# Expert phase: a small GpSimd instruction and its scratch tile placed between the arrival of the table entries and the indirect row gathers

A Trainium2 kernel in raw Bass, reviewed for correctness before it was run.

## The reference

~~~python
import numpy as np
import jax
import jax.numpy as jnp
def _softmax(x, axis=-1):
    return jax.nn.softmax(x, axis=axis)
def _gelu(x):
    return jax.nn.gelu(x, approximate=True)
def _silu(x):
    return jax.nn.silu(x)
def _sigmoid(x):
    return jax.nn.sigmoid(x)
def _layernorm(x, axis=-1, eps=1e-05):
    m = jnp.mean(x, axis=axis, keepdims=True)
    v = jnp.var(x, axis=axis, keepdims=True)
    return (x - m) / jnp.sqrt(v + eps)
def _scatter_add(tgt, idx, src, axis=0):
    return tgt.at[idx].add(src)
def _segment_sum(src, seg, n):
    return jax.ops.segment_sum(src, seg, n)
kernel_name = 'mk_audio_tower_d1_tok_audfeat2048_r4_b63ad5'
def setup_inputs(seed: int=0):
    np.random.seed(seed)
    _w = jnp.asarray
    def _rec_inputs():
        import jax
        import jax.numpy as jnp
        _rk = jax.random.key(seed)
        x = -0.000392918 + 0.999932 * jax.random.normal(jax.random.fold_in(_rk, 1), (128, 375, 64), jnp.float32)
        return x
    x = _rec_inputs()
    def _L0_tok_setup():
        import jax, jax.numpy as jnp
        import numpy as np
        TIN = 16
        FEAT = 64
        IN_DIM = TIN * FEAT
        HDIM = 512
        EPS = 1e-06
        def layer_norm(x, gamma, beta, eps):
            mu = jnp.mean(x, axis=-1, keepdims=True)
            var = jnp.mean(jnp.square(x - mu), axis=-1, keepdims=True)
            return (x - mu) * jax.lax.rsqrt(var + eps) * gamma + beta
        key = jax.random.key(seed)
        ks = jax.random.split(key, 4)
        x = jax.random.normal(ks[0], (64, 1024, FEAT), dtype=jnp.float32)
        W = jax.random.normal(ks[1], (IN_DIM, HDIM), dtype=jnp.float32) / np.sqrt(IN_DIM)
        b = jnp.zeros((HDIM,), dtype=jnp.float32)
        g1 = jnp.ones((IN_DIM,), dtype=jnp.float32)
        b1 = jnp.zeros((IN_DIM,), dtype=jnp.float32)
        g2 = jnp.ones((HDIM,), dtype=jnp.float32)
        b2 = jnp.zeros((HDIM,), dtype=jnp.float32)
        return {'x': x, 'W': W, 'b': b, 'g1': g1, 'b1': b1, 'g2': g2, 'b2': b2}
    _L0_tok_all = _L0_tok_setup()
    _L0_tok_in = {k: v for k, v in _L0_tok_all.items() if k in ('W', 'b', 'g1', 'b1', 'g2', 'b2')}
    del _L0_tok_all
    def _L0_attn_setup():
        import jax, jax.numpy as jnp
        import numpy as np
        EPS = 1e-06
        N_REP = 4
        def _qk_norm(a):
            a32 = a.astype(jnp.float32)
            var = jnp.mean(jnp.square(a32), axis=-1, keepdims=True)
            return (a32 * jax.lax.rsqrt(var + EPS)).astype(a.dtype)
        key = jax.random.key(seed)
        ks = jax.random.split(key, 5)
        B, Tq, C, H, D, Hkv = (2, 512, 512, 16, 128, 4)
        s = 0.02
        return {'x_q': jax.random.normal(ks[0], (B, Tq, C), dtype=jnp.float32), 'Wq': jax.random.normal(ks[1], (C, H, D), dtype=jnp.float32) * s, 'Wk': jax.random.normal(ks[2], (C, Hkv, D), dtype=jnp.float32) * s, 'Wv': jax.random.normal(ks[3], (C, Hkv, D), dtype=jnp.float32) * s, 'Wo': jax.random.normal(ks[4], (H * D, C), dtype=jnp.float32) * s}
    _L0_attn_all = _L0_attn_setup()
    _L0_attn_in = {k: v for k, v in _L0_attn_all.items() if k in ('Wq', 'Wk', 'Wv', 'Wo')}
    del _L0_attn_all
    def _L0_ffn_setup():
        import jax, jax.numpy as jnp
        import numpy as np
        BS, SLEN, DIM, HID, E, TOPK = (4, 512, 512, 448, 8, 2)
        key = jax.random.key(seed)
        ks = jax.random.split(key, 9)
        s = 0.02
        return {'x': jax.random.normal(ks[0], (BS, SLEN, DIM), jnp.float32), 'gate_w': jax.random.normal(ks[1], (DIM, E), jnp.float32) * s, 'w1': jax.random.normal(ks[2], (E, DIM, HID), jnp.float32) * s, 'w2': jax.random.normal(ks[3], (E, HID, DIM), jnp.float32) * s, 'w3': jax.random.normal(ks[4], (E, DIM, HID), jnp.float32) * s, 'sw1': jax.random.normal(ks[5], (DIM, HID), jnp.float32) * s, 'sw2': jax.random.normal(ks[6], (HID, DIM), jnp.float32) * s, 'sw3': jax.random.normal(ks[7], (DIM, HID), jnp.float32) * s, 'expert_bias': jnp.zeros((E,), jnp.float32)}
    _L0_ffn_all = _L0_ffn_setup()
    _L0_ffn_in = {k: v for k, v in _L0_ffn_all.items() if k in ('gate_w', 'w1', 'w2', 'w3', 'sw1', 'sw2', 'sw3', 'expert_bias')}
    del _L0_ffn_all
    return {'x': x, 'L0_tok_W': _L0_tok_in['W'], 'L0_tok_b': _L0_tok_in['b'], 'L0_tok_g1': _L0_tok_in['g1'], 'L0_tok_b1': _L0_tok_in['b1'], 'L0_tok_g2': _L0_tok_in['g2'], 'L0_tok_b2': _L0_tok_in['b2'], 'L0_attn_Wq': _L0_attn_in['Wq'], 'L0_attn_Wk': _L0_attn_in['Wk'], 'L0_attn_Wv': _L0_attn_in['Wv'], 'L0_attn_Wo': _L0_attn_in['Wo'], 'L0_ffn_gate_w': _L0_ffn_in['gate_w'], 'L0_ffn_w1': _L0_ffn_in['w1'], 'L0_ffn_w2': _L0_ffn_in['w2'], 'L0_ffn_w3': _L0_ffn_in['w3'], 'L0_ffn_sw1': _L0_ffn_in['sw1'], 'L0_ffn_sw2': _L0_ffn_in['sw2'], 'L0_ffn_sw3': _L0_ffn_in['sw3'], 'L0_ffn_expert_bias': _L0_ffn_in['expert_bias']}
def reference(x, L0_tok_W, L0_tok_b, L0_tok_g1, L0_tok_b1, L0_tok_g2, L0_tok_b2, L0_attn_Wq, L0_attn_Wk, L0_attn_Wv, L0_attn_Wo, L0_ffn_gate_w, L0_ffn_w1, L0_ffn_w2, L0_ffn_w3, L0_ffn_sw1, L0_ffn_sw2, L0_ffn_sw3, L0_ffn_expert_bias):
    import jax
    import jax.numpy as jnp
    def _L0_tok_ref(x, W, b, g1, b1, g2, b2):
        import jax, jax.numpy as jnp
        import numpy as np
        TIN = 16
        FEAT = 64
        IN_DIM = TIN * FEAT
        HDIM = 512
        EPS = 1e-06
        def layer_norm(x, gamma, beta, eps):
            mu = jnp.mean(x, axis=-1, keepdims=True)
            var = jnp.mean(jnp.square(x - mu), axis=-1, keepdims=True)
            return (x - mu) * jax.lax.rsqrt(var + eps) * gamma + beta
        bsz, T, F = x.shape
        n_patch = T // TIN
        x = x[:, :n_patch * TIN, :].reshape(bsz, n_patch, TIN * F)
        x = layer_norm(x, g1, b1, EPS)
        x = jnp.einsum('bpd,dh->bph', x, W) + b
        return layer_norm(x, g2, b2, EPS)
    def _L0_attn_ref(x_q, Wq, Wk, Wv, Wo):
        import jax, jax.numpy as jnp
        import numpy as np
        EPS = 1e-06
        N_REP = 4
        def _qk_norm(a):
            a32 = a.astype(jnp.float32)
            var = jnp.mean(jnp.square(a32), axis=-1, keepdims=True)
            return (a32 * jax.lax.rsqrt(var + EPS)).astype(a.dtype)
        B, Tq, C = x_q.shape
        D = Wq.shape[-1]
        q = jnp.einsum('btc,chd->bthd', x_q, Wq)
        k = jnp.einsum('btc,chd->bthd', x_q, Wk)
        v = jnp.einsum('btc,chd->bthd', x_q, Wv)
        q = _qk_norm(q)
        k = _qk_norm(k)
        k = jnp.repeat(k, N_REP, axis=2)
        v = jnp.repeat(v, N_REP, axis=2)
        scale = jnp.asarray(1.0 / np.sqrt(D), dtype=q.dtype)
        logits = jnp.einsum('bqhd,bkhd->bhqk', q, k) * scale
        attn = jax.nn.softmax(logits, axis=-1)
        out = jnp.einsum('bhqk,bkhd->bqhd', attn, v)
        out = out.reshape(B, Tq, -1)
        return out @ Wo
    def _L0_ffn_ref(x, gate_w, w1, w2, w3, sw1, sw2, sw3, expert_bias):
        import jax, jax.numpy as jnp
        import numpy as np
        BS, SLEN, DIM, HID, E, TOPK = (4, 512, 512, 448, 8, 2)
        bs, slen, dim = x.shape
        T = bs * slen
        xf = x.reshape(T, dim)
        scores = jax.nn.softmax((xf @ gate_w).astype(jnp.float32), axis=-1)
        _, sel = jax.lax.top_k(scores + expert_bias[None, :], TOPK)
        top_scores = jnp.take_along_axis(scores, sel, axis=1)
        flat_sel = sel.reshape(-1)
        counts = jnp.bincount(flat_sel, length=E).astype(jnp.int32)
        order = jnp.argsort(flat_sel, stable=True)
        top_scores_sorted = top_scores.reshape(-1)[order]
        token_idx = order // TOPK
        routed_in = xf[token_idx] * top_scores_sorted[:, None]
        h = jax.nn.silu(jax.lax.ragged_dot(routed_in, w1, counts)) * jax.lax.ragged_dot(routed_in, w3, counts)
        routed_out = jax.lax.ragged_dot(h, w2, counts)
        out = jax.nn.silu(xf @ sw1) * (xf @ sw3) @ sw2
        out = out.at[token_idx].add(routed_out)
        return out.reshape(bs, slen, dim)
    h = _L0_tok_ref(x, L0_tok_W, L0_tok_b, L0_tok_g1, L0_tok_b1, L0_tok_g2, L0_tok_b2)
    h = h + _L0_attn_ref(_layernorm(h, axis=-1), L0_attn_Wq, L0_attn_Wk, L0_attn_Wv, L0_attn_Wo)
    h = h + _L0_ffn_ref(_layernorm(h, axis=-1), L0_ffn_gate_w, L0_ffn_w1, L0_ffn_w2, L0_ffn_w3, L0_ffn_sw1, L0_ffn_sw2, L0_ffn_sw3, L0_ffn_expert_bias)
    return h
_drawn_inputs = setup_inputs
def setup_inputs(seed=0):
    import zlib
    import numpy as np
    out = dict(_drawn_inputs(seed))
    spreads = {'L0_tok_b': (0.0, 0.1),
     'L0_tok_g1': (1.0, 0.2),
     'L0_tok_b1': (0.0, 0.1),
     'L0_tok_g2': (1.0, 0.2),
     'L0_tok_b2': (0.0, 0.1),
     'L0_ffn_expert_bias': (0.0, 0.8)}
    factors = {'L0_ffn_gate_w': 8.0,
     'L0_ffn_w1': 8.0,
     'L0_ffn_w2': 8.0,
     'L0_ffn_w3': 8.0,
     'L0_ffn_sw1': 8.0,
     'L0_ffn_sw2': 8.0,
     'L0_ffn_sw3': 8.0}
    for name, (base, spread) in spreads.items():
        noise = np.random.default_rng([zlib.crc32(name.encode()), seed]).standard_normal(out[name].shape)
        drawn = base * np.exp(spread * noise) if base else spread * noise
        out[name] = jnp.asarray(drawn.astype(out[name].dtype))
    for name, factor in factors.items():
        out[name] = (out[name] * factor).astype(out[name].dtype)
    return out
~~~

## The kernel before

This version passed the check below.

Parts that the change does not touch are left out, as marked.

~~~python
from contextlib import ExitStack
import numpy as np
import concourse.bass as bass
from concourse import mybir
ALU = mybir.AluOpType
ACT = mybir.ActivationFunctionType
AX = mybir.AxisListType
F32 = mybir.dt.float32
F32R = mybir.dt.float32r
U32 = mybir.dt.uint32
P = 128
BATCH, FRAMES, FEAT, TIN = 128, 375, 64, 16
NPATCH = FRAMES // TIN
IN_DIM = TIN * FEAT
DIM = 512
TOK = BATCH * NPATCH
WSEQ = 16
WT = WSEQ * NPATCH
WIN = TOK // WT
ROWS = [128, 128, WT - 256]
TPW = len(ROWS)
KC = DIM // P
XC = IN_DIM // P
EPS_TOK = 1e-6
EPS_LN = 1e-5
# ... lines 26 to 34 left out
TPU = 2 * TPW
UNITS = WIN // 2
# ... lines 37 to 59 left out
def tokenise(nc, x, W, b, g1, b1, g2, b2, ident, h_sb, normed_t):
    with ExitStack() as ctx:
        def sb(name, shape, dt=F32):
            return ctx.enter_context(nc.sbuf_tensor(name, shape, dt))
        def sem(name):
            return ctx.enter_context(nc.semaphore(name))
# ... lines 66 to 74 left out
        bias_row = sb("bias_row", [P, DIM])
        turnstile = sb("turnstile", [P, 1])
        minus_half = sb("minus_half", [P, 1])
        xin = sb("xin", [P, 3, IN_DIM])
# ... lines 79 to 87 left out
        xt_ps = ctx.enter_context(nc.psum_tensor("xt_ps", [P, 4, KC, P], F32))
        acc = ctx.enter_context(nc.psum_tensor("acc", [P, 2, DIM], F32))
        ht_ps = ctx.enter_context(nc.psum_tensor("ht_ps", [P, 2, KC, P], F32))
# ... lines 91 to 243 left out
        def _(dve):
# ... lines 245 to 248 left out
            for c in range(XC):
                dve.tensor_scalar(w_raw[:, c, :], w_raw[:, c, :], g1_col[:, c:c + 1], None, ALU.mult)\
                    .then_inc(w_scaled, 1)
            dve.wait_ge(w_scaled, XC)
# ... lines 253 to 255 left out
            def statistics(n, at, source, eps):
                i, R = at[1] % 3, rows_of(at[1])
                halves = source.shape[-1] // DIM
                dve.memset(turnstile[:], 0.0)
                for k in range(halves):
                    dve.bn_stats(st[n][0:R, i, k, :], source[:, k * DIM:k * DIM + DIM]).then_inc(stats_done[n], 1)
                dve.wait_ge(stats_done[n], halves * (number(at) + 1))
                dve.memset(turnstile[:], 0.0)
                dve.bn_aggr(mv[n][0:R, i, :], st[n][0:R, i, 0:halves, :].rearrange("p a b -> p (a b)"))\
                    .then_inc(mv_done[n], 1)
# ... lines 266 to 268 left out
            def step(u, i):
                if at := back(u, i, XHAT):
                    k, R = at[1] % 3, rows_of(at[1])
                    dve.wait_ge(rstd_ready[0], number(at) + 1)
                    dve.tensor_scalar(xin[0:R, k, :], xin[0:R, k, :], mv[0][0:R, k, 0:1], rstd[0][0:R, k:k + 1],
                                      ALU.subtract, ALU.mult).then_inc(xhat_ready, 1)
                if at := back(u, i, XHAT + 1):
                    k, R = at[1] % 2, rows_of(at[1])
# ... lines 277 to 294 left out
                if at := back(u, i, LN2):
# ... lines 296 to 298 left out
                    dve.scalar_tensor_tensor(proj[0:R, k, :], proj[0:R, k, :], mv[1][0:R, s, 0:1], g2_row[0:R, :],
                                             ALU.subtract, ALU.mult).then_inc(centred, 1)
                    dve.wait_ge(centred, number(at) + 1)
                    dve.scalar_tensor_tensor(h, proj[0:R, k, :], rstd[1][0:R, s:s + 1], b2_row[0:R, :],
                                             ALU.mult, ALU.add).then_inc(h_ready, 1)
                    dve.wait_ge(h_ready, number(at) + 1)
                    statistics(2, at, h, EPS_LN)
                if at := back(u, i, LN3):
                    k, s, R = at[1] % 2, at[1] % 3, rows_of(at[1])
                    dve.wait_ge(rstd_ready[2], number(at) + 1)
                    dve.tensor_scalar(norm3[0:R, k, :], h_sb[0:R, number(at), :], mv[2][0:R, s, 0:1],
                                      rstd[2][0:R, s:s + 1], ALU.subtract, ALU.mult).then_inc(norm3_ready, 1)
                if at := back(u, i, HT):
                    k, R = at[1], rows_of(at[1])
# ... lines 313 to 316 left out
HEADS, KV_HEADS, HD = 16, 4, 128
REP = HEADS // KV_HEADS
GSEQ = 4
GT = GSEQ * NPATCH
GPW = WSEQ // GSEQ
QW = REP * HD
WCOLS = QW + 2 * HD + DIM
WPART = WCOLS // 2
EPS_QK = 1e-6
MASKED = -16384.0
BF16 = mybir.dt.bfloat16
TURNS = KV_HEADS * WIN // 2
TURNS_HEAD = WIN // 2
def attend(nc, Wq, Wk, Wv, Wo, ident, h_sb, normed_t):
    with ExitStack() as ctx:
        def sb(name, shape, dt=F32):
            return ctx.enter_context(nc.sbuf_tensor(name, shape, dt))
        def sem(name):
            return ctx.enter_context(nc.semaphore(name))
# ... lines 336 to 358 left out
        kv_ps = ctx.enter_context(nc.psum_tensor("kv_ps", [P, GPW, 2 * HD], F32))
        proj_ps = ctx.enter_context(nc.psum_tensor("proj_ps", [P, 2, DIM], F32))
        turn_ps = ctx.enter_context(nc.psum_tensor("turn_ps", [P, 2, DIM], F32))
        o_ps = ctx.enter_context(nc.psum_tensor("o_ps", [P, DIM], F32))
        den_ps = ctx.enter_context(nc.psum_tensor("den_ps", [P, DIM], F32))
# ... lines 364 to 394 left out
        K = GPW - 1
# ... lines 396 to 441 left out
        def _(pool):
# ... lines 443 to 454 left out
            def step(front, rear):
                if front:
                    for s in range(4):
                        R = GT if s == K else ROWS[s]
# ... lines 459 to 463 left out
        def _(act):
# ... lines 465 to 467 left out
            def step(front, rear):
# ... lines 469 to 504 left out
                def turned_high(s):
# ... lines 506 to 510 left out
                    else:
                        R = ROWS[s]
# ... lines 513 to 549 left out
        def _(pe):
# ... lines 551 to 558 left out
            def step(front, rear):
# ... lines 560 to 586 left out
                def turn(s):
                    R = GT if s == K else ROWS[s]
# ... lines 589 to 627 left out
                def output(j):
                    R = ROWS[j]
# ... lines 630 to 689 left out
        def _(dve):
# ... lines 691 to 695 left out
            def step(front, rear):
# ... lines 697 to 701 left out
                def sums(s):
                    R = GT if s == K else ROWS[s]
# ... lines 704 to 706 left out
                    dve.wait_ge(summed, 4 * f + s + 1)
                    dve.tensor_scalar(var[0:R, s, :], ssq[0:R, s, :], 1.0 / HD, EPS_QK, ALU.mult, ALU.add)\
                        .then_inc(var_ready, 1)
                def normalise(s):
                    R = GT if s == K else ROWS[s]
# ... lines 712 to 716 left out
                    dve.tensor_tensor(normed[0:R, s % 2, :].rearrange("p (h d) -> p h d", h=REP), raw,
                                      rs[0:R, s, :].unsqueeze(2).broadcast_to([R, REP, HD]), ALU.mult)\
                        .then_inc(normalised, 1)
                def values_low():
# ... lines 721 to 728 left out
                def divide(g):
                    dve.wait_ge(pv_done, 4 * r + g + 1)
                    dve.wait_ge(rden_taken, 4 * r + g + 1)
                    if g or not first_step(rear):
                        dve.wait_ge(o_lo_done, 4 * r + g)
                    dve.tensor_tensor(o_norm[:], o_ps[:, 0:REP * GT], rden[:], ALU.mult).then_inc(o_norm_ready, 1)
                def out_low(g):
                    dve.wait_ge(o_hi_done, 4 * r + g + 1)
# ... lines 737 to 739 left out
                def turned_low(s):
# ... lines 741 to 744 left out
                    else:
                        R = ROWS[s]
# ... lines 747 to 750 left out
                def add(j):
                    R = ROWS[j]
# ... lines 753 to 815 left out
EXPERTS, HID = 8, 448
MC = 4
HC = HID // MC
TILES = WIN * TPW
SLOTS = 256
BLOCKS = (2 * TOK + EXPERTS * (SLOTS - 1)) // SLOTS
LIMITS = -(-TOK // SLOTS)
def route_and_share(nc, gate_w, bias, sw1, sw2, sw3, ident, h_sb, normed_t, rows, table, slots, expert_of):
    with ExitStack() as ctx:
        def sb(name, shape, dt=F32):
            return ctx.enter_context(nc.sbuf_tensor(name, shape, dt))
        def sem(name):
            return ctx.enter_context(nc.semaphore(name))
# ... lines 829 to 836 left out
        rstd = sb("frstd", [P, 3])
        turnstile = sb("fturnstile", [P, 1])
        norm = sb("norm", [P, 3, DIM])
        ht = sb("fht", [P, 3, 2, KC, P], F32R)
# ... lines 841 to 877 left out
        ht_ps = ctx.enter_context(nc.psum_tensor("fht_ps", [P, 2, KC, P], F32))
        gu_ps = ctx.enter_context(nc.psum_tensor("gu_ps", [P, 2, 2, DIM], F32))
        y_ps = ctx.enter_context(nc.psum_tensor("y_ps", [P, 2, DIM], F32))
# ... lines 881 to 917 left out
        NORM, LOW, LOGITS = 1, 2, 3
# ... lines 919 to 953 left out
        def _(pool):
# ... lines 955 to 988 left out
            for n in range(TILES):
                R = ROWS[n % TPW]
# ... lines 991 to 1029 left out
        def _(pe):
# ... lines 1031 to 1067 left out
            def window(u, i):
# ... lines 1069 to 1085 left out
                for j in range(TPW):
                    R = ROWS[j]
                    slot = (TPW * i + j) % 2
                    if not (known and TPW * n + j < 2):
                        pe.wait_ge(h_added, TPW * n + j - 1)
                    for c in range(MC):
                        if j == 0:
                            pe.wait_ge(hid_lo_done, MC * n + c + 1)
                        tok = slice(j * P, j * P + R)
                        h, hl = hid_hi[:, c, tok], hid_lo[:, c, tok]
                        for q, (lhs, rhs) in enumerate(((h, w2_hi), (hl, w2_hi), (h, w2_lo))):
                            mm = pe.matmul(y_ps[0:R, slot, :], lhs, rhs[:, c, :], start=c == 0 and q == 0,
                                           stop=c == MC - 1 and q == 2)
                    mm.then_inc(y_done, 1)
            run_steps(pe, WIN // 2, 2, 0, window)
        @block.vector
        def _(dve):
            dve.wait_ge(gate_hi_done, 1)
            dve.tensor_tensor(gate_lo[:], gate[:], gate_hi[:].bitcast(F32), ALU.subtract).then_inc(gate_ready, 1)
            dve.wait_ge(consts, 6)
            def step(u, i):
                if at := back(u, i, 0):
                    k, R = at[1] % 3, rows_of(at[1])
                    h = h_sb[0:R, bass.ds(number(at), 1), :].rearrange("p a n -> p (a n)")
                    dve.bn_stats(st[0:R, k, :], h).then_inc(stats_done, 1)
                    dve.wait_ge(stats_done, number(at) + 1)
                    dve.memset(turnstile[:], 0.0)
                    dve.bn_aggr(mv[0:R, k, :], st[0:R, k, :]).then_inc(mv_done, 1)
                    dve.wait_ge(mv_done, number(at) + 1)
                    dve.tensor_scalar(ve[0:R, k:k + 1], mv[0:R, k, 1:2], EPS_LN, None, ALU.add).then_inc(var_ready, 1)
                if at := back(u, i, NORM):
                    k, R = at[1] % 3, rows_of(at[1])
                    h = h_sb[0:R, bass.ds(number(at), 1), :].rearrange("p a n -> p (a n)")
                    if not first(at, 3):
                        dve.wait_ge(rows_stored[k], 16 * (at[0] * 2 + at[1] // 3))
                        dve.wait_ge(ht_done, number(at) - 2)
                    dve.wait_ge(rstd_ready, number(at) + 1)
                    dve.tensor_scalar(norm[0:R, k, :], h, mv[0:R, k, 0:1], rstd[0:R, k:k + 1], ALU.subtract,
                                      ALU.mult).then_inc(norm_ready, 1)
                if at := back(u, i, LOW):
                    k, R = at[1], rows_of(at[1])
                    dve.wait_ge(ht_hi_done, number(at) + 1)
                    dve.tensor_tensor(ht[:, k % 3, 1, :, 0:R], ht_ps[:, k % 2, :, 0:R],
                                      ht[:, k % 3, 0, :, 0:R].bitcast(F32), ALU.subtract).then_inc(ht_lo_done, 1)
                if at := back(u, i, LOGITS):
                    k, R = at[1], rows_of(at[1])
                    dve.wait_ge(gate_done, number(at) + 1)
                    dve.tensor_copy(logits[0:R, bass.ds(number(at), 1), :].rearrange("p a e -> p (a e)"),
                                    y_ps[0:R, k % 2, 0:EXPERTS]).then_inc(logits_ready, 1)
            tile_steps(dve, LOGITS, step)
            dve.wait_ge(logits_ready, TILES)
            dve.wait_ge(consts_in, 32)
            dve.wait_ge(consts, 14 + EXPERTS + LIMITS + BLOCKS)
            done = 0
            def over_experts(a):
                return a.unsqueeze(2).broadcast_to(grid)
            def over_tiles(a):
                return a.unsqueeze(1).broadcast_to(grid)
            def then(instruction):
                nonlocal done
                done += 1
                instruction.then_inc(routed, 1)
                dve.wait_ge(routed, done)
            then(dve.tensor_reduce(best[:], logits[:], AX.X, ALU.max))
            dve.tensor_tensor(work[:], logits[:], over_experts(best[:]), ALU.subtract).then_inc(centred, 1)
            dve.wait_ge(exp_done, 1)
            then(dve.tensor_reduce(best[:], scores[:], AX.X, ALU.add))
            then(dve.reciprocal(slot_f[:], best[:]))
            then(dve.tensor_tensor(scores[:], scores[:], over_experts(slot_f[:]), ALU.mult))
            then(dve.tensor_tensor(work[:], scores[:], over_tiles(bias_row[:]), ALU.add))
            for k in range(2):
                then(dve.tensor_reduce(best[:], work[:], AX.X, ALU.max))
                then(dve.tensor_tensor(key[:], work[:], over_experts(best[:]), ALU.is_equal))
                then(dve.tensor_tensor(key[:], key[:], over_tiles(falling[:]), ALU.mult))
                then(dve.tensor_reduce(best[:], key[:], AX.X, ALU.max))
                then(dve.tensor_tensor(chosen[k][:], key[:], over_experts(best[:]), ALU.is_equal))
                if k == 0:
                    then(dve.scalar_tensor_tensor(work[:], chosen[0][:], -3e38, work[:], ALU.mult, ALU.add))
                then(dve.tensor_tensor(chosen[k][:], chosen[k][:], over_experts(valid[:]), ALU.mult))
            then(dve.tensor_tensor(key[:], chosen[0][:], chosen[1][:], ALU.add))
            dve.tensor_copy(both[:], key[:]).then_inc(counts_ready, 1)
            then(dve.tensor_reduce(counts[:], key[:].rearrange("p t e -> p e t"), AX.X, ALU.add))
            dve.tensor_copy(per_row[:], counts[:]).then_inc(counts_ready, 1)
            for k in range(2):
                then(dve.tensor_tensor(work[:], chosen[k][:], scores[:], ALU.mult))
                then(dve.tensor_reduce(payload[:, :, k, 1].bitcast(F32), work[:], AX.X, ALU.add))
            dve.wait_ge(ranks_done, 1)
            dve.wait_ge(counts_done, 1)
            then(dve.tensor_copy(counts[:], gu_ps[:, 0, 1, 0:EXPERTS]))
            wide = [P, EXPERTS, LIMITS]
            then(dve.tensor_tensor(over[:], counts[:].unsqueeze(2).broadcast_to(wide),
                                   limits[:].unsqueeze(1).broadcast_to(wide), ALU.is_gt))
            then(dve.tensor_reduce(blocks[:], over[:], AX.X, ALU.add))
            then(dve.tensor_copy(upto[:], blocks[:]))
            for n in range(1, EXPERTS):
                then(dve.tensor_tensor(upto[:, n:n + 1], upto[:, n - 1:n], blocks[:, n:n + 1], ALU.add))
            then(dve.tensor_tensor(start[:], upto[:], blocks[:], ALU.subtract))
            then(dve.tensor_scalar(start[:], start[:], float(SLOTS), None, ALU.mult))
            then(dve.tensor_tensor(rank[:], gu_ps[:, 0, 0, 0:TILES * EXPERTS].rearrange("p (t e) -> p t e", e=EXPERTS),
                                   over_tiles(start[:]), ALU.add))
            for k in range(2):
                then(dve.tensor_tensor(work[:], chosen[k][:], rank[:], ALU.mult))
                then(dve.tensor_reduce(slot_f[:], work[:], AX.X, ALU.add))
                dve.tensor_copy(slots[:, k, :], slot_f[:]).then_inc(slots_ready, 1)
                dve.wait_ge(slots_ready, k + 1)
            wide = [P, BLOCKS, EXPERTS]
            then(dve.tensor_tensor(passed[:], block_no[:].unsqueeze(2).broadcast_to(wide),
                                   upto[:].unsqueeze(1).broadcast_to(wide), ALU.is_ge))
            then(dve.tensor_reduce(expert_f[:], passed[:], AX.X, ALU.add))
            dve.tensor_scalar(expert_of[:], expert_f[0:1, :], float(EXPERTS - 1), None, ALU.min).then_inc(slots_ready, 1)
            dve.tensor_scalar(turnstile[:], turnstile[:], 1.0, None, ALU.mult).then_inc(slots_ready, 1)
            dve.wait_ge(w_hi_done, 2)
            dve.tensor_tensor(w13_lo[:].rearrange("p k c n -> p (k c n)"), raw[:],
                              w13_hi[:].rearrange("p k c n -> p (k c n)").bitcast(F32), ALU.subtract)\
                .then_inc(w_lo_done, 1)
            dve.tensor_tensor(w2_lo[:], raw2[:], w2_hi[:].bitcast(F32), ALU.subtract).then_inc(w_lo_done, 1)
            def window(u, i):
                n, known = u * 2 + i, isinstance(u, int)
                def low(m):
                    dve.wait_ge(hid_hi_done, MC * n + m + 1)
                    dve.tensor_tensor(hid_lo[:, m, :], hidden[:, m % 2, :], hid_hi[:, m, :].bitcast(F32), ALU.subtract)\
                        .then_inc(hid_lo_done, 1)
                for m in range(MC):
                    dve.wait_ge(silu_done, MC * n + m + 1)
                    dve.tensor_tensor(hidden[:, m % 2, :], gu_ps[0:HC, m % 2, 1, 0:WT], gated[:, m % 2, :], ALU.mult)\
                        .then_inc(hidden_ready, 1)
                    low(m)
                for j in range(TPW):
                    R = ROWS[j]
                    tile = h_sb[0:R, bass.ds(n * TPW + j, 1), :].rearrange("p a n -> p (a n)")
                    dve.wait_ge(y_done, TPW * n + j + 1)
                    dve.tensor_tensor(tile, y_ps[0:R, (TPW * i + j) % 2, :], tile, ALU.add).then_inc(h_added, 1)
            run_steps(dve, WIN // 2, 2, 0, window)
def run_experts(nc, w1, w2, w3, ident, rows, table, expert_of, routed_out):
    with ExitStack() as ctx:
        def sb(name, shape, dt=F32):
            return ctx.enter_context(nc.sbuf_tensor(name, shape, dt))
        def sem(name):
            return ctx.enter_context(nc.semaphore(name))
        HALVES = SLOTS // P
        raw = sb("eraw", [P, KC, 2, HID])
        raw2 = sb("eraw2", [HC, MC, DIM])
        w13_hi = sb("ew13_hi", [P, 2, KC, 2, HID], F32R)
        w13_lo = sb("ew13_lo", [P, 2, KC, 2, HID], F32R)
        w2_hi = sb("ew2_hi", [HC, 2, MC, DIM], F32R)
        w2_lo = sb("ew2_lo", [HC, 2, MC, DIM], F32R)
        entry = sb("entry", [P, 2, HALVES, 2], U32)
        gathered = sb("gathered", [P, 2, HALVES, DIM])
        xt_hi = sb("ext_hi", [P, KC, SLOTS], F32R)
        xt_lo = sb("ext_lo", [P, KC, SLOTS], F32R)
        gated = sb("egated", [HC, 2, SLOTS])
        hidden = sb("ehidden", [HC, 2, SLOTS])
        hid_hi = sb("ehid_hi", [HC, MC, SLOTS], F32R)
        hid_lo = sb("ehid_lo", [HC, MC, SLOTS], F32R)
        y = sb("y", [P, HALVES, DIM])
        xt_ps = ctx.enter_context(nc.psum_tensor("ext_ps", [P, HALVES, KC, P], F32))
        gu_ps = ctx.enter_context(nc.psum_tensor("egu_ps", [P, MC, 2, SLOTS], F32))
        y_ps = ctx.enter_context(nc.psum_tensor("ey_ps", [P, HALVES, DIM], F32))
        w_in = [sem(f"ew_in{c}") for c in range(KC)]
        w_hi_done = sem("ew_hi_done")
        w_lo_done = sem("ew_lo_done")
        entry_in = sem("entry_in")
        gathered_in = [sem(f"gathered_in{k}") for k in range(2)]
        scaled = sem("scaled")
        turned = sem("eturned")
        turned_hi = sem("eturned_hi")
        turned_lo = sem("eturned_lo")
        gu_done = sem("egu_done")
        silu_done = sem("esilu_done")
        hidden_ready = sem("ehidden_ready")
        hid_hi_done = sem("ehid_hi_done")
        hid_lo_done = sem("ehid_lo_done")
        y_done = sem("ey_done")
        y_taken = sem("y_taken")
        y_stored = [sem(f"y_stored{k}") for k in range(HALVES)]
        BTURNS = BLOCKS // 2
        assert BLOCKS % 2 == 0
        def steps(eng, step):
            def both(u, i):
                step(earlier(u, i, 0, BTURNS, 2), earlier(u, i, 1, BTURNS, 2))
            run_steps(eng, BTURNS, 2, 1, both)
        def count(at):
            return at[0] * 2 + at[1]
        def is_first(at, n=1):
            return isinstance(at[0], int) and count(at) < n
        block = ctx.enter_context(nc.Block())
        @block.sync
        def _(sp):
            def step(front, rear):
                if front:
                    f = count(front)
                    e = sp.value_load(expert_of[0:1, bass.ds(f, 1)], min_val=0, max_val=EXPERTS - 1)
                    for c in range(KC):
                        if not is_first(front):
                            sp.wait_ge(w_lo_done, KC * (f - 1) + c + 1)
                        for k, w in enumerate((w1, w3)):
                            sp.dma_start(raw[:, c, k, :], w[bass.ds(e, 1), c * P:c * P + P, :]
                                         .rearrange("a p n -> (a p) n")).then_inc(w_in[c], 16)
                        sp.dma_start(raw2[:, c, :], w2[bass.ds(e, 1), c * HC:c * HC + HC, :]
                                     .rearrange("a p n -> (a p) n")).then_inc(w_in[c], 16)
            steps(sp, step)
        @block.gpsimd
        def _(pool):
            def step(front, rear):
                if front:
                    (u, i), f = front, count(front)
                    if not is_first(front, 2):
                        pool.wait_ge(turned, HALVES * (f - 1))
                    pool.dma_start(entry[:, i], table[bass.ds(f * SLOTS, SLOTS), :]
                                   .rearrange("(h p) w -> p h w", p=P)).then_inc(entry_in, 16)
                    pool.wait_ge(entry_in, 16 * (f + 1))
                    for half in range(HALVES):
                        pool.indirect_dma_start(out=gathered[:, i, half, :], out_offset=None, in_=rows[:, :],
                                                in_offset=bass.IndirectOffsetOnAxis(ap=entry[:, i, half, 0:1], axis=0))\
                            .then_inc(gathered_in[i], 16)
            steps(pool, step)
        @block.scalar
        def _(act):
            def step(front, rear):
                f, r = front and count(front), rear and count(rear)
                def weights(c):
                    i = front[1]
                    act.wait_ge(w_in[c], 48 * (f + 1))
                    if c == 0 and not is_first(front, 2):
                        act.wait_ge(y_done, HALVES * (f - 1))
                    act.copy(w13_hi[:, i, c], raw[:, c]).then_inc(w_hi_done, 1)
                    act.copy(w2_hi[:, i, c, :], raw2[:, c, :]).then_inc(w_hi_done, 1)
                def rows_high(half):
                    act.wait_ge(turned, HALVES * f + half + 1)
                    act.copy(xt_hi[:, :, half * P:half * P + P], xt_ps[:, half]).then_inc(turned_hi, 1)
                def silu(m):
                    act.wait_ge(gu_done, MC * r + m + 1)
                    if m >= 2 or not is_first(rear):
                        act.wait_ge(hidden_ready, MC * r + m - 1)
                    act.activation(gated[:, m % 2, :], gu_ps[0:HC, m, 0, :], ACT.Silu).then_inc(silu_done, 1)
                def hidden_high(m):
                    act.wait_ge(hidden_ready, MC * r + m + 1)
                    if m == 0 and not is_first(rear):
                        act.wait_ge(y_done, HALVES * r)
                    act.copy(hid_hi[:, m, :], hidden[:, m % 2, :]).then_inc(hid_hi_done, 1)
                def take(half):
                    act.wait_ge(y_done, HALVES * r + half + 1)
                    if not is_first(rear):
                        act.wait_ge(y_stored[half], 16 * r)
                    act.copy(y[:, half, :], y_ps[:, half, :]).then_inc(y_taken, 1)
                def store(half):
                    act.wait_ge(y_taken, HALVES * r + half + 1)
                    act.dma_start(routed_out[bass.ds(r * SLOTS + half * P, P), :], y[:, half, :])\
                        .then_inc(y_stored[half], 16)
                for m in range(MC):
                    if rear:
                        silu(m)
                        hidden_high(m)
                    if front:
                        weights(m)
                if front:
                    for half in range(HALVES):
                        rows_high(half)
                if rear:
                    for half in range(HALVES):
                        take(half)
                        store(half)
            steps(act, step)
            for stored in y_stored:
                act.wait_ge(stored, 16 * BLOCKS)
        @block.tensor
        def _(pe):
            def step(front, rear):
                f, r = front and count(front), rear and count(rear)
                def gate_and_up(m):
                    i = rear[1]
                    if m == 0:
                        pe.wait_ge(turned_lo, HALVES * (r + 1))
                        pe.wait_ge(w_lo_done, KC * (r + 1))
                    if not is_first(rear):
                        pe.wait_ge(hidden_ready, MC * (r - 1) + m + 1)
                    cols = slice(m * HC, m * HC + HC)
                    for k in range(2):
                        for c in range(KC):
                            w, wl = w13_hi[:, i, c, k, cols], w13_lo[:, i, c, k, cols]
                            for q, (lhs, rhs) in enumerate(((w, xt_hi), (wl, xt_hi), (w, xt_lo))):
                                mm = pe.matmul(gu_ps[0:HC, m, k, :], lhs, rhs[:, c, :], start=c == 0 and q == 0,
                                               stop=c == KC - 1 and q == 2)
                    mm.then_inc(gu_done, 1)
                def turn(half):
                    i = front[1]
                    pe.wait_ge(scaled, HALVES * f + half + 1)
                    if rear:
                        pe.wait_ge(turned_lo, HALVES * (f - 1) + half + 1)
                    for c in range(KC):
                        mm = pe.transpose(xt_ps[:, half, c, :], gathered[:, i, half, c * P:c * P + P], ident[:])
                    mm.then_inc(turned, 1)
                def down(half):
                    i = rear[1]
                    if not is_first(rear):
                        pe.wait_ge(y_taken, HALVES * (r - 1) + half + 1)
                    for c in range(MC):
                        if half == 0:
                            pe.wait_ge(hid_lo_done, MC * r + c + 1)
                        tok = slice(half * P, half * P + P)
                        h, hl = hid_hi[:, c, tok], hid_lo[:, c, tok]
                        for q, (lhs, rhs) in enumerate(((h, w2_hi), (hl, w2_hi), (h, w2_lo))):
                            mm = pe.matmul(y_ps[:, half, :], lhs, rhs[:, i, c, :], start=c == 0 and q == 0,
                                           stop=c == MC - 1 and q == 2)
                    mm.then_inc(y_done, 1)
                if rear:
                    for m in range(MC):
                        gate_and_up(m)
                if front:
                    for half in range(HALVES):
                        turn(half)
                if rear:
                    for half in range(HALVES):
                        down(half)
            steps(pe, step)
        @block.vector
        def _(dve):
            def step(front, rear):
                f, r = front and count(front), rear and count(rear)
                def weights(c):
                    i = front[1]
                    dve.wait_ge(w_hi_done, 2 * (KC * f + c + 1))
                    dve.tensor_tensor(w13_lo[:, i, c], raw[:, c], w13_hi[:, i, c].bitcast(F32), ALU.subtract)
                    dve.tensor_tensor(w2_lo[:, i, c, :], raw2[:, c, :], w2_hi[:, i, c, :].bitcast(F32), ALU.subtract)\
                        .then_inc(w_lo_done, 1)
                def scale(half):
                    i = front[1]
                    if half == 0:
                        dve.wait_ge(gathered_in[i], 16 * HALVES * (front[0] + 1))
                    x = gathered[:, i, half, :]
                    dve.tensor_scalar(x, x, entry[:, i, half, 1:2].bitcast(F32), None, ALU.mult).then_inc(scaled, 1)
                def rows_low(half):
                    dve.wait_ge(turned_hi, HALVES * f + half + 1)
                    cols = slice(half * P, half * P + P)
                    dve.tensor_tensor(xt_lo[:, :, cols], xt_ps[:, half], xt_hi[:, :, cols].bitcast(F32),
                                      ALU.subtract).then_inc(turned_lo, 1)
                def multiply(m):
                    dve.wait_ge(silu_done, MC * r + m + 1)
                    dve.tensor_tensor(hidden[:, m % 2, :], gu_ps[0:HC, m, 1, :], gated[:, m % 2, :], ALU.mult)\
                        .then_inc(hidden_ready, 1)
                def hidden_low(m):
                    dve.wait_ge(hid_hi_done, MC * r + m + 1)
                    dve.tensor_tensor(hid_lo[:, m, :], hidden[:, m % 2, :], hid_hi[:, m, :].bitcast(F32),
                                      ALU.subtract).then_inc(hid_lo_done, 1)
                if front:
                    for half in range(HALVES):
                        scale(half)
                for m in range(MC):
                    if rear:
                        multiply(m)
                        hidden_low(m)
                    if front:
                        weights(m)
                if front:
                    for half in range(HALVES):
                        rows_low(half)
            steps(dve, step)
def combine(nc, h_sb, slots, routed_out, out):
    RING = 6
    flat = out.rearrange("b p d -> (b p) d")
    with ExitStack() as ctx:
        picked = ctx.enter_context(nc.sbuf_tensor("picked", [P, RING, 2, DIM], F32))
        picked_in = [ctx.enter_context(nc.semaphore(f"picked_in{k}")) for k in range(RING)]
        added = ctx.enter_context(nc.semaphore("added"))
        stored = ctx.enter_context(nc.semaphore("out_stored"))
        block = ctx.enter_context(nc.Block())
        @block.gpsimd
        def _(pool):
            for n in range(TILES):
                R = ROWS[n % TPW]
# ... lines 1456 to 1462 left out
        def _(dve):
            for n in range(TILES):
                R = ROWS[n % TPW]
# ... lines 1466 to 1479 left out
def build(nc, x, W, b, g1, b1, g2, b2, Wq, Wk, Wv, Wo, gate_w, w1, w2, w3, sw1, sw2, sw3, bias, out):
    normed_t = nc.dram_tensor("normed_t", (WIN, P, 2, KC, WT), F32).ap()
    rows = nc.dram_tensor("rows", (TOK, DIM), F32).ap()
    table = nc.dram_tensor("table", (BLOCKS * SLOTS, 2), U32).ap()
    routed_out = nc.dram_tensor("routed_out", (BLOCKS * SLOTS, DIM), F32).ap()
    with ExitStack() as ctx:
        ident = ctx.enter_context(nc.sbuf_tensor("ident", [P, P], F32))
        h_sb = ctx.enter_context(nc.sbuf_tensor("h_sb", [P, WIN * TPW, DIM], F32))
# ... lines 1488 to 1490 left out
        slots = ctx.enter_context(nc.sbuf_tensor("slots", [P, 2, TILES], U32))
        expert_of = ctx.enter_context(nc.sbuf_tensor("expert_of", [1, BLOCKS], U32))
# ... lines 1493 to 1495 left out
def constants(nc, ident):
    with nc.semaphore("cleared") as cleared, nc.Block() as block:
# ... lines 1498 to 1503 left out
_INS = ['x', 'L0_tok_W', 'L0_tok_b', 'L0_tok_g1', 'L0_tok_b1', 'L0_tok_g2', 'L0_tok_b2', 'L0_attn_Wq', 'L0_attn_Wk',
        'L0_attn_Wv', 'L0_attn_Wo', 'L0_ffn_gate_w', 'L0_ffn_w1', 'L0_ffn_w2', 'L0_ffn_w3', 'L0_ffn_sw1',
        'L0_ffn_sw2', 'L0_ffn_sw3', 'L0_ffn_expert_bias']
def kernel(**inputs):
# ... lines 1508 to 1512 left out
    for name in _INS:
        a = _np.ascontiguousarray(inputs[name])
        arrays[f"in_{name}"] = a
        args.append(nc.dram_tensor(f"in_{name}", a.shape, mybir.dt.from_np(a.dtype), kind="ExternalInput").ap())
    args.append(nc.dram_tensor("out_dram", (BATCH, NPATCH, DIM), F32, kind="ExternalOutput").ap())
# ... lines 1518 to 1520 left out
~~~

## The change

In the routed-expert phase, GpSimd loads 256 table entries per block, waits for them, and uses them as row indices for two indirect gathers. The change puts a one-column compute instruction on GpSimd between that wait and the gathers, so that a real engine instruction passes the wait before descriptor generation reads `entry`. It follows the `turnstile` idiom already used on the Vector engine around the statistics instructions. The scratch tile is zeroed once under its own semaphore and then multiplied by itself in every block, so its value stays zero.

~~~diff
--- before.py
+++ after.py
@@ -1237,15 +1237,17 @@
         hidden = sb("ehidden", [HC, 2, SLOTS])
         hid_hi = sb("ehid_hi", [HC, MC, SLOTS], F32R)
         hid_lo = sb("ehid_lo", [HC, MC, SLOTS], F32R)
         y = sb("y", [P, HALVES, DIM])
+        turnstile = sb("eturnstile", [P, 1])
         xt_ps = ctx.enter_context(nc.psum_tensor("ext_ps", [P, HALVES, KC, P], F32))
         gu_ps = ctx.enter_context(nc.psum_tensor("egu_ps", [P, MC, 2, SLOTS], F32))
         y_ps = ctx.enter_context(nc.psum_tensor("ey_ps", [P, HALVES, DIM], F32))
         w_in = [sem(f"ew_in{c}") for c in range(KC)]
         w_hi_done = sem("ew_hi_done")
         w_lo_done = sem("ew_lo_done")
         entry_in = sem("entry_in")
+        turnstile_set = sem("turnstile_set")
         gathered_in = [sem(f"gathered_in{k}") for k in range(2)]
         scaled = sem("scaled")
         turned = sem("eturned")
         turned_hi = sem("eturned_hi")
@@ -1285,16 +1287,19 @@
                                      .rearrange("a p n -> (a p) n")).then_inc(w_in[c], 16)
             steps(sp, step)
         @block.gpsimd
         def _(pool):
+            pool.memset(turnstile[:], 0.0).then_inc(turnstile_set, 1)
+            pool.wait_ge(turnstile_set, 1)
             def step(front, rear):
                 if front:
                     (u, i), f = front, count(front)
                     if not is_first(front, 2):
                         pool.wait_ge(turned, HALVES * (f - 1))
                     pool.dma_start(entry[:, i], table[bass.ds(f * SLOTS, SLOTS), :]
                                    .rearrange("(h p) w -> p h w", p=P)).then_inc(entry_in, 16)
                     pool.wait_ge(entry_in, 16 * (f + 1))
+                    pool.tensor_tensor(turnstile[:], turnstile[:], turnstile[:], ALU.mult)
                     for half in range(HALVES):
                         pool.indirect_dma_start(out=gathered[:, i, half, :], out_offset=None, in_=rows[:, :],
                                                 in_offset=bass.IndirectOffsetOnAxis(ap=entry[:, i, half, 0:1], axis=0))\
                             .then_inc(gathered_in[i], 16)
~~~

## The check

The check is the build for the chip, then a run in the instruction-level simulator with its race detector on. The run must end, and the outputs must be finite and agree with the reference within bounds. The ways it can end:

A. it passes
B. a data race: two accesses to the same memory (SBUF, PSUM or DRAM) that nothing orders, a PSUM bank conflict among them
C. a semaphore race: a wait that different increments can meet, or an increment or clear that is not ordered with a wait and can change what the wait sees
D. deadlock or hang: instructions wait on each other for ever, whether the build finds the cycle, the simulator stops, or the run times out
E. NaN or inf turns up in an output or on the way
F. wrong values: finite, but they differ from the reference by more than the check allows
G. a read of memory that was never written or still holds another tile's data, or an access out of bounds
H. the build refuses the kernel: no space, an operand or instruction that the hardware rules do not allow, or a check of the builder such as low-precision accumulation
I. the chip stops the program with an error

## The review, before the run

**Least trusted: the loop-carried use of `turnstile`.** `pool.tensor_tensor(turnstile[:], turnstile[:], turnstile[:], ALU.mult)` reads and writes the same 128×1 tile once per block. BLOCKS = (5888 + 2040) // 256 = 30, so it runs 30 times. It carries no `then_inc`.

- The first read is covered: `pool.memset(turnstile[:], 0.0).then_inc(turnstile_set, 1)`, then `pool.wait_ge(turnstile_set, 1)`.
- Trip f+1 reads what trip f wrote, and no increment from the compute instruction itself is ever awaited.
- Between two trips GpSimd issues two gathers and the next entry load, then blocks on `pool.wait_ge(entry_in, 16 * (f + 1))`. From the third block it also waits on `turned`, which follows from the gathers of two blocks earlier.
- The `entry_in` signal comes from a DMA issued after the multiply. It proves that the queue moved on, not formally that the multiply's write landed. The ACT path in this phase does not rely on that inference: `store` waits on `y_taken` before its DMA.

What favours safety is the layout. Input and output are the same 128 partitions. The Trainium skill's "GPSIMD Engine Reference" gives each core its own 16 partitions and warns about consecutive instructions only where a different core wrote the data. Here every core reads back only its own lane, in its own queue order. No other engine touches the tile. A detector that demands a completion semaphore for every same-engine read-after-write would still report it, so this remains the main risk.

**Semaphore `turnstile_set`.** One increment, one wait for 1, both on GpSimd before the loop. No later increment can meet that wait, and there is no clear. Safe.

**`entry_in` and `gathered_in`.** Counts are unchanged: 16 per block against 16·(f+1), and 32 per use of a slot against `16 * HALVES * (front[0] + 1)`. The new instruction touches neither. Safe.

**`entry[:, i]` reuse.** Block f overwrites the slot of block f−2 after `turned >= 2·(f−1)`. That requires both halves of block f−2 scaled and transposed, hence gathered. Unchanged and ordered.

**Deadlock.** The new instruction waits on nothing of its own, and the memset precedes everything else on GpSimd. The cycle of gathers, scale, turn and `turned` has the same edges as before.

**SBUF space.** The named expert-phase tiles add up to about 145,440 bytes per partition. `h_sb` adds 49,152, and `ident`, `slots` and `expert_of` under 1 KiB. That is near 195,400 of roughly 212,990 usable bytes, so one padded column fits. PSUM is untouched.

**Semaphore budget.** About 25 are live in this phase against the 256 on the core, of which some are reserved.

**Legality.** Both operands are fp32 in SBUF, start at the same partition and have the same shape. GpSimd can run a `tensor_tensor` and does not touch PSUM here. The tile is allocated inside the same `ExitStack`, after `y`.

**Uninitialised reads and numerics.** The tile is zeroed before its first read, and 0·0 = 0 on all 30 trips. Nothing consumes it, so no output value depends on it, even on a stale read.

**Interaction with the Vector engine.** The skill's SBUF page describes a shared port with GpSimd. That costs time, not correctness.

**Loop shape.** `if front:` guards the multiply, so the draining trip, which has no front block, skips it. The initial memset is outside `step` and is emitted once.

The surrounding logic is unaffected, and the one unsynchronised chain stays within single GpSimd lanes and is spaced by a completed DMA each trip. That narrowly favours a pass.

A 0.55, B 0.38, C 0.01, D 0.01, E 0.01, F 0.01, G 0.01, H 0.02, I 0.00

Forecast: A.

## The result

The version failed with a data race.

~~~text
RaceCondition: Single-core race (core 0)
READ(eturnstile) without proper synchronization with prior op WRITE(eturnstile) which is Pool instruction #394, but this READ is only synchronized with Pool instructions through #392.
Prior Instruction I-6596 :  PL TensorTensor wait:S[entry_in]>=16 out=[dt.float32@eturnstile_set:[[1, 128], [1, 1]]] in=[dt.float32@eturnstile_set:[[1, 128], [1, 1]], dt.float32@eturnstile_set:[[1, 128], [1, 1]]] op=AluOpType.mult 
Current Instruction I-6605 :  PL TensorTensor wait:S[entry_in]>=32 out=[dt.float32@eturnstile_set:[[1, 128], [1, 1]]] in=[dt.float32@eturnstile_set:[[1, 128], [1, 1]], dt.float32@eturnstile_set:[[1, 128], [1, 1]]] op=AluOpType.mult 
~~~

## The repair

A later version passed the same check. Against the failing version:

~~~diff
--- before.py
+++ after.py
@@ -1232,19 +1232,19 @@
         entry = sb("entry", [P, 2, HALVES, 2], U32)
         gathered = sb("gathered", [P, 2, HALVES, DIM])
         xt_hi = sb("ext_hi", [P, KC, SLOTS], F32R)
         xt_lo = sb("ext_lo", [P, KC, SLOTS], F32R)
         gated = sb("egated", [HC, 2, SLOTS])
         hidden = sb("ehidden", [HC, 2, SLOTS])
         hid_hi = sb("ehid_hi", [HC, MC, SLOTS], F32R)
         hid_lo = sb("ehid_lo", [HC, MC, SLOTS], F32R)
         y = sb("y", [P, HALVES, DIM])
-        turnstile = sb("eturnstile", [P, 1])
+        turnstile = sb("eturnstile", [P, 2])
         xt_ps = ctx.enter_context(nc.psum_tensor("ext_ps", [P, HALVES, KC, P], F32))
         gu_ps = ctx.enter_context(nc.psum_tensor("egu_ps", [P, MC, 2, SLOTS], F32))
         y_ps = ctx.enter_context(nc.psum_tensor("ey_ps", [P, HALVES, DIM], F32))
         w_in = [sem(f"ew_in{c}") for c in range(KC)]
         w_hi_done = sem("ew_hi_done")
         w_lo_done = sem("ew_lo_done")
         entry_in = sem("entry_in")
         turnstile_set = sem("turnstile_set")
         gathered_in = [sem(f"gathered_in{k}") for k in range(2)]
@@ -1292,19 +1292,22 @@
             pool.wait_ge(turnstile_set, 1)
             def step(front, rear):
                 if front:
                     (u, i), f = front, count(front)
                     if not is_first(front, 2):
                         pool.wait_ge(turned, HALVES * (f - 1))
                     pool.dma_start(entry[:, i], table[bass.ds(f * SLOTS, SLOTS), :]
                                    .rearrange("(h p) w -> p h w", p=P)).then_inc(entry_in, 16)
                     pool.wait_ge(entry_in, 16 * (f + 1))
-                    pool.tensor_tensor(turnstile[:], turnstile[:], turnstile[:], ALU.mult)
+                    if not is_first(front):
+                        pool.wait_ge(turnstile_set, f + 1)
+                    pool.tensor_tensor(turnstile[:, 0:1], turnstile[:, 1:2], turnstile[:, 1:2], ALU.mult)\
+                        .then_inc(turnstile_set, 1)
                     for half in range(HALVES):
                         pool.indirect_dma_start(out=gathered[:, i, half, :], out_offset=None, in_=rows[:, :],
                                                 in_offset=bass.IndirectOffsetOnAxis(ap=entry[:, i, half, 0:1], axis=0))\
                             .then_inc(gathered_in[i], 16)
             steps(pool, step)
         @block.scalar
         def _(act):
             def step(front, rear):
                 f, r = front and count(front), rear and count(rear)
~~~

## Which parts matter

Each of these was run through the same check:

- only the part of the repair at lines 1241 to 1241 (from `turnstile = sb("eturnstile", [P, 1])`) of the failing version: failed with a data race, as before
- only the part of the repair at lines 1301 to 1301 (from `pool.tensor_tensor(turnstile[:], turnstile[:], turnstile[:], ALU.mult)`) of the failing version: was refused by the build ("IndexError: slice (Some(1), Some(2), None) for dimension 1 is out of range [0, 1] for [128, 1] /   line 1268, in steps: run_steps(eng, BTURNS, 2, 1, both) /   line 41, in run_steps: step(0, i)")

## Why

**The lines.** The fault is the in-place multiply, which has no increment:

`pool.tensor_tensor(turnstile[:], turnstile[:], turnstile[:], ALU.mult)`

It runs once per block on GpSimd. Each trip after the first reads and overwrites the column that the previous trip wrote. Nothing announces its completion, so no wait in the loop orders one trip's write before the next trip's read.

**How the message arises.**

- The memset increments `turnstile_set`, and `pool.wait_ge(turnstile_set, 1)` covers the first multiply's read.
- Block 0 waits for `entry_in` at 16 · (0 + 1) = 16. This is I-6596, with `wait:S[entry_in]>=16`, and its write is Pool instruction #394.
- Two gathers and the next entry load follow.
- Block 1 waits for `entry_in` at 16 · (1 + 1) = 32. This is I-6605, with `wait:S[entry_in]>=32`.
- Block 1 skips the wait on `turned`, because `is_first(front, 2)` holds for it. Its only gate between the two multiplies is therefore a DMA completion.

The second entry load is issued after the first multiply. Its arrival shows that the GpSimd queue went past that multiply, not that the multiply completed. The tool accordingly credits the read only with "Pool instructions through #392", while the write is #394. The message does not say which instruction #392 is.

Later blocks would be no better. From block 2 the wait is for `turned` at 2·(f−1), which stands for the gathers of block f−2. The multiply of block f−1 still has no awaited completion.

**The repair.** It makes two changes to the multiply and one to the tile.

- *Completion order.* The multiply gains `.then_inc(turnstile_set, 1)`, and every block but the first executes `pool.wait_ge(turnstile_set, f + 1)`. Before block f the increments are one from the memset and f from earlier multiplies, which is exactly f + 1. The wait therefore requires the previous multiply to have finished.
- *Separate columns.* The multiply reads `turnstile[:, 1:2]` and writes `turnstile[:, 0:1]`. Column 1 is written only by the memset, so no trip reads another trip's output. The write after write on column 0 remains, and the new wait orders it.
- *Width.* `turnstile = sb("eturnstile", [P, 2])` makes room for the second column.

This is real ordering, not merely a way to quiet the check.

**What the partial runs decide.** The wider tile alone failed with a data race as before, because the multiply was still in place and unawaited. The new multiply lines alone were refused with an `IndexError`, because column 1:2 does not exist in a `[128, 1]` tile. The width is thus needed only because the new multiply reads a second column.

**What is not settled.** No run separates the column split from the increment and wait. By counting, the increment and wait on the original in-place, one-column tile should order both read after write and write after write, and would be the smaller repair (not run). The split without the wait would remove the reported read but leave the unordered write on column 0 (not run).

## On a chip

Probably only the checker objects: no output depends on the tile's value, and a stale read would still return zero, because the memset is awaited and 0·0 = 0. The Trainium skill's "GPSIMD Engine Reference" measures stale reads where a different core wrote the partitions, while here each core would read back its own. No chip run is shown.

## The review in hindsight

The review named the cause, ranked it first and gave B 0.38, but forecast A. It had already written that the DMA signal proves "that the queue moved on, not formally that the multiply's write landed", which is the tool's complaint in substance.

The step that went wrong is the last one, "That narrowly favours a pass." The lane layout bears on what a chip would do, and the review had already found that the DMAs do not prove the write landed. Neither was a reason to expect the detector to accept a same-engine read with no awaited completion.

The printed code pointed to the strict rule. In the tokeniser, `dve.wait_ge(centred, number(at) + 1)` stands between two Vector instructions that touch the same rows of `proj`. In `route_and_share`, the helper `then` increments and waits after each routing instruction it wraps.

The borrowed idiom also differs. In `route_and_share`, the Vector `turnstile` memset reads nothing, and the next Vector instruction's increment is awaited by `dve.wait_ge(mv_done, number(at) + 1)`. In the expert loop on GpSimd, only DMAs increment anything after the new multiply.

## What to carry to other kernels

When a dummy instruction is added to a loop as a spacer, check what it reads and writes from one trip to the next as strictly as for real data. Here the detector reported an unordered same-engine read of a scratch column although no output depends on its value. A DMA issued later on the same queue does not show that an earlier compute instruction completed; put an increment on the compute instruction and wait for it. Where possible, let a spacer read a location that is written before the loop, with that write awaited, and that the loop never writes; still order the spacer's repeated writes.
